# A change to a kernel

A Trainium2 kernel in raw Bass. Each change is traced through the code before it is run; then its result is given, and at the end why.

## The inputs

From the reference program:

~~~python
kernel_name = 'mk_metaformer_d1_conv_nchw96_r4_876c02'
~~~

The reference program's inputs, by name, type and shape:

~~~text
x: float32 [8, 24, 64, 64]
L0_ffn_W1: float32 [96, 24]
L0_ffn_b1: float32 [96]
L0_ffn_W2: float32 [24, 96]
L0_ffn_b2: float32 [24]
~~~

## The kernel

This version passes the check below. Lines that stand in the diff are not repeated here, as marked.

~~~python
# ... lines 1 to 5 stand in the diff
AX_X = mybir.AxisListType.X
AX_XY = mybir.AxisListType.XY
I32 = mybir.dt.int32
ACT = mybir.ActivationFunctionType
F32 = mybir.dt.float32
F16 = mybir.dt.float16
E5M2 = mybir.dt.float8e5
U16 = mybir.dt.uint16
BF16 = mybir.dt.bfloat16
P = 128
B, C, H, W = 8, 24, 64, 64
HIDDEN = 4 * C
HALVES = 2
PIX = B * H * W // P // HALVES
GROUPS = 4
GPIX = PIX // GROUPS
Q = 4
J = GPIX // Q
JP = J // 2
# ... lines 25 to 31 stand in the diff
S_MIN, S_MAX, ALPHA = 1, 5, 5.0
BASE_CUT = [0.5 + math.log(k / (8 - k)) / ALPHA for k in (1, 3, 5, 7)]
ADJ_CUT = [0.5 - math.log(3) / ALPHA, 0.5 + math.log(3) / ALPHA]
# ... lines 35 to 45 stand in the diff
            return ctx.enter_context(nc.sbuf_tensor(name, shape, dt))
        def pb(name, shape, dt):
# ... lines 48 to 57 stand in the diff
        mask1 = CST[0:CQ, P + PIX:P + PIX + Q]
        mask2 = CST[:, P + PIX + Q:P + PIX + Q + TILES * Q]
        w1f = sb("w1f", [CQ, HIDDEN], F32)
        w2f = sb("w2f", [P, TILES, C], F32)
        b1f = sb("b1f", [P, TILES], F32)
        b2f = sb("b2f", [P, CQ], F32)
        w1q = sb("w1q", [CQ, Q, HIDDEN], E5M2)
        w2q = sb("w2q", [P, TILES, C, Q], E5M2)
        b1e = sb("b1e", [P, TILES], E5M2)
        b2e = sb("b2e", [P, CQ], E5M2)
# ... lines 68 to 73 stand in the diff
        vinv = sb("vinv", [P, PIX], F32)
        xg = sb("xg", [P, HALVES, PIX], F32)
        quad = sb("quad", [P, QUAD], F32)
        peak = sb("peak", [QUAD, P], F32)
        peak1 = sb("peak1", [QUAD, 1], F32)
        uneven = sb("uneven", [QUAD, 1], I32)
        quad_t = sb("quad_t", [P, QUAD], F32)
        quad_r = sb("quad_r", [P, 1], F32)
        spread = sb("spread", [P, QUAD], F32)
        turned = sb("turned", [P, PIX], F32)
        pad_a = sb("pad_a", [P, 2, W + 2], F32)
        pad_b = sb("pad_b", [P, 2, W + 2], F32)
        flat_a = sb("flat_a", [P, 2, W], F32)
        flat_b = sb("flat_b", [P, 2, W], F32)
        root = sb("root", [P, 2, W], F32)
        rng = sb("rng", [P, 1], F32)
        rinv = sb("rinv", [P, 1], F32)
        quarter = sb("quarter", [P, 4], F32)
        base = sb("base", [P, 4], F32)
# ... lines 93 to 301 stand in the diff
            def link(ins):
# ... lines 303 to 325 stand in the diff
                step(nc.vector.tensor_copy(quad_t[:], quad_r[:].broadcast_to([P, QUAD])))
                step(nc.vector.transpose(spread[:], quad_t[:]))
            def to_columns(step, out, rows):
                step(nc.vector.transpose(turned[:], rows))
                step(nc.vector.tensor_copy(out.rearrange("p k (i r) -> p r k i", r=2),
                                           turned[:].rearrange("p (r k i) -> p r k i", r=2, k=2)))
            def to_rows(step, out, columns):
                step(nc.vector.tensor_copy(turned[:].rearrange("p (r k i) -> p r k i", r=2, k=2),
                                           columns.rearrange("p k (i r) -> p r k i", r=2)))
                step(nc.vector.transpose(out, turned[:]))
            def visit_factor(step, h, v):
                step(nc.vector.tensor_scalar(vinv[:], v, EPS_V, None, ALU.add))
                step(nc.vector.reciprocal(vinv[:], vinv[:]))
                step(nc.vector.tensor_tensor(fac[:, h], v, vinv[:], ALU.mult))
            def uneven_visits(h):
                done = [0]
                def step(ins):
                    done[0] += 1
                    ins.then_inc(s_gen[h], 1)
                    dve.wait_ge(s_gen[h], done[0])
                tt, ts, stt = nc.vector.tensor_tensor, nc.vector.tensor_scalar, nc.vector.scalar_tensor_tensor
                for buf in (pad_a, pad_b):
                    step(nc.vector.memset(buf[:], 0.0))
                step(ts(pad_a[:, :, 1:W + 1], xg[:, h].rearrange("p (r w) -> p r w", r=2), 1.0 / C, None, ALU.mult))
                step(tt(flat_a[:], pad_a[:, :, 0:W], pad_a[:, :, 2:W + 2], ALU.subtract))
                step(stt(flat_b[:], pad_a[:, :, 1:W + 1], 2.0, pad_a[:, :, 0:W], ALU.mult, ALU.add))
                step(tt(flat_b[:], flat_b[:], pad_a[:, :, 2:W + 2], ALU.add))
                to_columns(step, pad_a[:, :, 1:H + 1], flat_a[:].rearrange("p r w -> p (r w)"))
                to_columns(step, pad_b[:, :, 1:H + 1], flat_b[:].rearrange("p r w -> p (r w)"))
                step(nc.vector.memset(pad_a[:, :, 0:1], 0.0))
                step(stt(flat_a[:], pad_a[:, :, 1:H + 1], 2.0, pad_a[:, :, 0:H], ALU.mult, ALU.add))
                step(tt(flat_a[:], flat_a[:], pad_a[:, :, 2:H + 2], ALU.add))
                step(tt(flat_b[:], pad_b[:, :, 0:H], pad_b[:, :, 2:H + 2], ALU.subtract))
                step(tt(flat_a[:], flat_a[:], flat_a[:], ALU.mult))
                step(tt(flat_b[:], flat_b[:], flat_b[:], ALU.mult))
                step(tt(flat_a[:], flat_a[:], flat_b[:], ALU.add))
                step(ts(flat_a[:], flat_a[:], EPS_MAG, None, ALU.add))
                step(nc.vector.tensor_single_scalar(root[:].bitcast(I32), flat_a[:].bitcast(I32), 1,
                                                    ALU.logical_shift_right))
                step(ts(root[:].bitcast(I32), root[:].bitcast(I32), float(0x1FBD1E00), None, ALU.add))
                for _ in range(NEWTON):
                    step(nc.vector.reciprocal(flat_b[:], root[:]))
                    step(tt(flat_b[:], flat_b[:], flat_a[:], ALU.mult))
                    step(tt(root[:], root[:], flat_b[:], ALU.add))
                    step(ts(root[:], root[:], 0.5, None, ALU.mult))
                step(nc.vector.tensor_reduce(quad[:, 0:1], root[:], AX_XY, ALU.max))
                step(nc.vector.tensor_reduce(quad[:, 1:2], root[:], AX_XY, ALU.min))
                step(ts(quad[:, 1:2], quad[:, 1:2], -1.0, None, ALU.mult))
                image_spread(step, ALU.max)
                step(tt(rng[:], spread[:, 0:1], spread[:, 1:2], ALU.add))
                step(ts(rinv[:], rng[:], EPS_MAG, None, ALU.add))
                step(nc.vector.reciprocal(rinv[:], rinv[:]))
                step(ts(rng[:], rng[:], 0.0, None, ALU.is_gt))
                step(tt(rinv[:], rinv[:], rng[:], ALU.mult))
                step(nc.vector.memset(pad_a[:], 0.0))
                step(ts(pad_a[:, :, 1:H + 1], root[:], spread[:, 1:2], rinv[:], ALU.add, ALU.mult))
                step(nc.vector.tensor_reduce(quad[:, 0:4].rearrange("p (k l) -> p k l", k=2),
                                             pad_a[:, :, 1:H + 1].rearrange("p k (l i) -> p k l i", l=2),
                                             AX_X, ALU.add))
                image_spread(step, ALU.add)
                step(nc.vector.memset(quad[:], 0.0))
                step(ts(quarter[:].rearrange("p (l k) -> p l k", l=2), spread[:, 0:4].rearrange("p (k l) -> p l k", k=2),
                        4.0 / (H * W), None, ALU.mult))
                step(ts(base[:], quarter[:], BASE_CUT[0], 1.0, ALU.is_lt, ALU.add))
                for cut, op in zip(BASE_CUT[1:], (ALU.is_le, ALU.is_lt, ALU.is_le)):
                    step(stt(base[:], quarter[:], cut, base[:], op, ALU.add))
                step(tt(flat_a[:], pad_a[:, :, 0:H], pad_a[:, :, 1:H + 1], ALU.add))
                step(tt(flat_a[:], flat_a[:], pad_a[:, :, 2:H + 2], ALU.add))
                step(nc.vector.memset(pad_b[:], 0.0))
                to_rows(step, flat_b[:].rearrange("p r w -> p (r w)"), flat_a[:])
                step(nc.vector.tensor_copy(pad_b[:, :, 1:W + 1], flat_b[:]))
                step(tt(flat_a[:], pad_b[:, :, 0:W], pad_b[:, :, 1:W + 1], ALU.add))
                step(tt(flat_a[:], flat_a[:], pad_b[:, :, 2:W + 2], ALU.add))
                step(ts(flat_a[:], flat_a[:], 1.0 / 9.0, None, ALU.mult))
                step(ts(flat_b[:], flat_a[:], ADJ_CUT[0], -1.0, ALU.is_lt, ALU.mult))
                step(stt(flat_b[:], flat_a[:], ADJ_CUT[1], flat_b[:], ALU.is_gt, ALU.add))
                to_columns(step, flat_a[:], flat_b[:].rearrange("p r w -> p (r w)"))
                for d, adj in enumerate((flat_b, flat_b, flat_a, flat_a)):
                    walk = stride[:, :, 2 * d:2 * d + 2].rearrange("p l k -> p k l")
                    if d % 2:
                        walk = walk[:, :, ::-1]
                    step(ts(walk, adj[:], base[:, d:d + 1], float(S_MIN), ALU.add, ALU.max))
                step(ts(stride[:], stride[:], float(S_MAX), None, ALU.min))
                step(nc.vector.memset(left[:], 0.0))
                at = done[0]
                with dve.Fori(0, W) as pos:
                    dve.wait_ge(s_gen[h], 2 * pos + at)
                    stt(hit[:, bass.ds(pos, 1), :], left[:], 0.0, stride[:, bass.ds(pos, 1), :],
                        ALU.is_equal, ALU.mult).then_inc(s_gen[h], 1)
                    dve.wait_ge(s_gen[h], 2 * pos + at + 1)
                    stt(left[:], left[:], -1.0, hit[:, bass.ds(pos, 1), :], ALU.add, ALU.add).then_inc(s_gen[h], 1)
                done[0] += 2 * W
                dve.wait_ge(s_gen[h], done[0])
                step(ts(hit[:], hit[:], 0.0, None, ALU.is_gt))
                way = [hit[:, :, 2 * d:2 * d + 2].rearrange("p l k -> p k l") for d in range(4)]
                step(tt(flat_a[:], way[2], way[3][:, :, ::-1], ALU.add))
                to_rows(step, flat_b[:].rearrange("p r w -> p (r w)"), flat_a[:])
# ... lines 423 to 483 stand in the diff
            link(nc.vector.tensor_copy(b2q[:], b2e[:]))
            nc.vector.tensor_tensor(w1q[:], w1f[:, None, :].broadcast_to([CQ, Q, HIDDEN]),
                                    mask1[:, :, None].broadcast_to([CQ, Q, HIDDEN]), ALU.mult, saturate=False)
            for t in range(TILES):
                last = nc.vector.tensor_tensor(w2q[:, t], w2f[:, t, :, None].broadcast_to([P, C, Q]),
# ... lines 489 to 521 stand in the diff
    i = np.arange(H)
    hits = (i % 4 == 0).astype(np.float32) + ((H - 1 - i) % 4 == 0)
    v = hits[:, None] + hits[None, :]
    v = np.tile(v.reshape(32, PIX), (4, 1))
    mask1 = np.zeros((P, Q), np.float32)
    mask1[:CQ] = np.arange(CQ)[:, None] % Q == np.arange(Q)
    rows = np.arange(TILES)[None, :] * P + np.arange(P)[:, None]
    mask2 = (rows[:, :, None] // HIDDEN == np.arange(Q)).reshape(P, TILES * Q)
    return np.concatenate([ident, v, mask1, mask2], axis=1).astype(np.float32)
def kernel(x, L0_ffn_W1, L0_ffn_b1, L0_ffn_W2, L0_ffn_b2):
# ... lines 532 to 540 stand in the diff
        "in_w2": np.ascontiguousarray(np.tile(np.asarray(L0_ffn_W2).T, (Q, 1)).reshape(TILES, P, C).transpose(1, 0, 2)),
        "in_b2": np.ascontiguousarray(np.tile(np.repeat(np.asarray(L0_ffn_b2), Q), (P, 1))),
    }
# ... lines 544 to 551 stand in the diff
~~~

## The check

Each version is built for the chip and then run in the instruction-level simulator with its race detector on. The run must end, and the outputs must be finite and agree with the reference within bounds. A version can fail by a data race, a semaphore race, a deadlock, NaN or inf, wrong values, a read of memory that it has not written, or a refusal by the build. The simulator fills memory that was never written with NaN and refuses most reads of bytes that still belong to an earlier tile.

## Change 1, to the kernel above

~~~diff
--- before.py
+++ after.py
@@ -1,5 +1,6 @@
 import math
 from contextlib import ExitStack
+from types import SimpleNamespace
 import concourse.bass as bass
 from concourse import mybir
 ALU = mybir.AluOpType
@@ -25,7 +26,11 @@
 CQ = C * Q
 TILES = Q * HIDDEN // P
 NG = HALVES * GROUPS
-SLABS = 4
+UNITS = 4
+UG = NG // UNITS
+UPIX = PIX * HALVES // UNITS
+SLABS = 2
+CB = 2
 CS = C // SLABS
 QUAD = 32
 QUADS = P // QUAD
@@ -35,11 +40,15 @@
 NEWTON = 4
 EPS_MAG = 1e-6
 EPS_V = 1e-6
-FLAT = -1.0
+FLAT = 8e-7
 EPS_LN_C = 1e-6
 EPS_LN_T = 1e-5
 NY = 3
 NH = 2
+NZ = 2
+WARM = 10
+ADD_ON_VECTOR = [6, 7]
+ADD_ON_POOL = [n for n in range(NG) if n not in ADD_ON_VECTOR]
 def metaformer_block(nc, x, consts, w1, b1, w2, b2, out):
     with ExitStack() as ctx:
         def sb(name, shape, dt):
@@ -48,10 +57,10 @@
             return ctx.enter_context(nc.psum_tensor(name, shape, dt))
         def sem(name):
             return ctx.enter_context(nc.semaphore(name))
-        X = sb("X", [P, HALVES, GROUPS, C, GPIX], F32)
-        D = sb("D", [P, HALVES, GROUPS, C, GPIX], F32)
-        X2 = sb("X2", [P, HALVES, GROUPS, C, GPIX], F32)
-        SQ = sb("SQ", [P, SLABS, GROUPS, CS * GPIX], F32)
+        X = sb("X", [P, NG, C, GPIX], F32)
+        D = sb("D", [P, NG, C, GPIX], F32)
+        F = sb("F", [P, NG, C, GPIX], F32)
+        SQ = sb("SQ", [P, SLABS, UG, CS * GPIX], F32)
         CST = sb("CST", [P, consts.shape[1]], F32)
         ident = CST[:, 0:P]
         v_flat = CST[:, P:P + PIX]
@@ -68,6 +77,8 @@
         b1q = sb("b1q", [P, TILES], F32)
         b2q = sb("b2q", [P, CQ], F16)
         identq = sb("identq", [P, P], BF16)
+        warm = sb("warm", [P, 512], BF16)
+        eps0 = sb("eps0", [P, 1], F32)
         epsc = sb("epsc", [P, 1], F32)
         epst = sb("epst", [P, 1], F32)
         fac = sb("fac", [P, HALVES, PIX], F32)
@@ -93,209 +104,254 @@
         stride = sb("stride", [P, W, 8], F32)
         hit = sb("hit", [P, W, 8], F32)
         left = sb("left", [P, 1, 8], F32)
-        m = sb("m", [P, HALVES, PIX], F32)
-        res = sb("res", [P, HALVES, PIX], F32)
-        var = sb("var", [P, HALVES, PIX], F32)
-        std = sb("std", [P, HALVES, PIX], F32)
-        r = sb("r", [P, HALVES, PIX], F32)
-        a = sb("a", [P, HALVES, PIX], F32)
-        k = sb("k", [P, HALVES, PIX], F32)
-        k2 = sb("k2", [P, HALVES, PIX], F32)
-        std2 = sb("std2", [P, HALVES, PIX], F32)
-        g = sb("g", [P, HALVES, PIX], F32)
+        m = sb("m", [P, UNITS, UPIX], F32)
+        xsum = sb("xsum", [P, UNITS, UPIX], F32)
+        res = sb("res", [P, UNITS, UPIX], F32)
+        var = sb("var", [P, UNITS, UPIX], F32)
+        std = sb("std", [P, UNITS, UPIX], F32)
+        r = sb("r", [P, UNITS, UPIX], F32)
+        a = sb("a", [P, UNITS, UPIX], F32)
+        k = sb("k", [P, UNITS, UPIX], F32)
+        k2 = sb("k2", [P, UNITS, UPIX], F32)
+        std2 = sb("std2", [P, UNITS, UPIX], F32)
+        g = sb("g", [P, UNITS, UPIX], F32)
         XQ = sb("XQ", [P, 2, JP, CQ, 2], E5M2)
         XT = sb("XT", [CQ, 2, JP * P], BF16)
         Y16 = sb("Y16", [P, NY, J * P], F16)
         H16 = sb("H16", [P, NH, J * P], F16)
         HQ = sb("HQ", [P, 2, TILES, J * P], U16)
         Z1 = sb("Z1", [P, 2, J, CQ], F16)
-        Z2 = sb("Z2", [P, 2, J, CQ], F16)
+        Z2 = sb("Z2", [P, NZ, J, CQ], F16)
         pH = pb("pH", [P, 2, J * P], F32)
         pT = pb("pT", [P, JP * P], BF16)
         pY = pb("pY", [P, 2, 512], F32)
-        pS = pb("pS", [P, HALVES, 2, PIX], F32)
-        s_x = [[sem(f"s_x{h}{i}") for i in range(SLABS)] for h in range(HALVES)]
+        pS = pb("pS", [P, 2, UG, CB, GPIX], F32)
+        s_x = [[sem(f"s_x{u}{i}") for i in range(SLABS)] for u in range(UNITS)]
         s_cst = sem("s_cst")
         s_w = sem("s_w")
-        s_out = sem("s_out")
         s_idq = sem("s_idq")
         s_wq = sem("s_wq")
+        s_warm = sem("s_warm")
         s_eps = sem("s_eps")
         s_sum = sem("s_sum")
+        s_mean = sem("s_mean")
         s_d = sem("s_d")
         s_sq = sem("s_sq")
+        s_ssq = sem("s_ssq")
         s_var = sem("s_var")
-        s_vc = sem("s_vc")
         s_std = sem("s_std")
-        s_a = sem("s_a")
-        s_v2 = sem("s_v2")
-        s_std2 = sem("s_std2")
-        s_x2 = sem("s_x2")
-        s_ad = sem("s_ad")
-        s_xq = sem("s_xq")
-        s_t = sem("s_t")
-        s_xt = sem("s_xt")
-        s_h = sem("s_h")
-        s_y16 = sem("s_y16")
-        s_h16 = sem("s_h16")
-        s_hq = sem("s_hq")
-        s_y = sem("s_y")
-        s_z1 = sem("s_z1")
-        s_z2 = sem("s_z2")
-        s_res = sem("s_res")
+        s_flag = sem("s_flag")
         s_link = sem("s_link")
+        s_again = sem("s_again")
         s_gen = [sem(f"s_gen{h}") for h in range(HALVES)]
+        def pass_semaphores(i):
+            return SimpleNamespace(
+                a=sem(f"s_a{i}"), v2=sem(f"s_v2{i}"), std2=sem(f"s_std2{i}"), g=sem(f"s_g{i}"),
+                ad=sem(f"s_ad{i}"), xad=[sem(f"s_xad{i}{n}") for n in range(NG)],
+                xq=sem(f"s_xq{i}"), t=sem(f"s_t{i}"), xt=sem(f"s_xt{i}"), h=sem(f"s_h{i}"),
+                y16=sem(f"s_y16{i}"), h16=sem(f"s_h16{i}"), hq=sem(f"s_hq{i}"),
+                y=sem(f"s_y{i}"), z1=sem(f"s_z1{i}"), z2=sem(f"s_z2{i}"),
+                res=sem(f"s_res{i}"), resv=sem(f"s_resv{i}"), out=sem(f"s_out{i}"))
+        flat_pass, uneven_pass = pass_semaphores(0), pass_semaphores(1)
+        def is_uneven(eng):
+            eng.wait_ge(s_flag, 1)
+            return eng.value_load(uneven[0:1, :]) != 0
+        def result_ready(eng, s, n):
+            if n in ADD_ON_VECTOR:
+                eng.wait_ge(s.resv, ADD_ON_VECTOR.index(n) + 1)
+            else:
+                eng.wait_ge(s.res, ADD_ON_POOL.index(n) + 1)
         block = ctx.enter_context(nc.Block())
         @block.sync
         def _(sp):
-            for h in range(HALVES):
+            def store(s):
+                for n in range(NG):
+                    result_ready(sp, s, n)
+                    sp.dma_start(out[n], F[:, n]).then_inc(s.out, 16)
+            sp.dma_start(CST[:, 0:P], consts[:, 0:P]).then_inc(s_cst, 16)
+            for u in range(UNITS):
                 for i in range(SLABS):
-                    sp.dma_start(X[:, h, :, i * CS:(i + 1) * CS, :],
-                                 x[h, :, :, i * CS:(i + 1) * CS, :]).then_inc(s_x[h][i], 16)
-            for n in range(NG):
-                h, i = divmod(n, GROUPS)
-                sp.wait_ge(s_res, n + 1)
-                sp.dma_start(out[h, :, i], X2[:, h, i]).then_inc(s_out, 16)
-            sp.wait_ge(s_out, 16 * NG)
+                    sp.dma_start(X[:, u * UG:(u + 1) * UG, i * CS:(i + 1) * CS, :],
+                                 x[u * UG:(u + 1) * UG, :, i * CS:(i + 1) * CS, :].rearrange("n p c s -> p n (c s)")
+                                 ).then_inc(s_x[u][i], 16)
+            store(flat_pass)
+            uneven_map = is_uneven(sp)
+            sp.wait_ge(flat_pass.out, 16 * NG)
+            with sp.If(uneven_map):
+                store(uneven_pass)
+                sp.wait_ge(uneven_pass.out, 16 * NG)
         @block.gpsimd
         def _(pool):
+            def add_conv(s, n):
+                if n % UG == 0:
+                    pool.wait_ge(s.a, n // UG + 1)
+                pool.wait_ge(s_d, SLABS * (n // UG + 1))
+                au = a[:, n // UG].rearrange("p (g s) -> p g s", g=UG)[:, n % UG, None, :].broadcast_to([P, C, GPIX])
+                nc.gpsimd.tensor_tensor(F[:, n], D[:, n], au, ALU.mult).then_inc(s.ad, 1)
+                pool.wait_ge(s.ad, n + 1)
+                pool.dma_start(F[:, n], X[:, n], accum_op=ALU.add).then_inc(s.xad[n], 16)
+            def add_ffn(s, n):
+                pool.wait_ge(s.xad[n], 16)
+                pool.wait_ge(s.z2, n + 1)
+                fv = F[:, n].rearrange("p c (q j) -> p (c q) j", j=J)
+                nc.gpsimd.tensor_tensor(fv, fv, Z2[:, n % NZ].rearrange("p j k -> p k j"), ALU.add).then_inc(s.res, 1)
+            def residual(s):
+                for n in range(NG + 1):
+                    if n < NG:
+                        add_conv(s, n)
+                    if n >= 1 and n - 1 in ADD_ON_POOL:
+                        add_ffn(s, n - 1)
+            nc.gpsimd.memset(eps0[:], 1.0).then_inc(s_eps, 1)
             nc.gpsimd.memset(epsc[:], EPS_LN_C).then_inc(s_eps, 1)
             nc.gpsimd.memset(epst[:], EPS_LN_T).then_inc(s_eps, 1)
-            def add_conv(n):
-                h, i = divmod(n, GROUPS)
-                if i == 0:
-                    pool.wait_ge(s_a, h + 1)
-                ab = a[:, h, None, i * GPIX:(i + 1) * GPIX].broadcast_to([P, C, GPIX])
-                nc.gpsimd.tensor_tensor(X2[:, h, i], D[:, h, i], ab, ALU.mult).then_inc(s_ad, 1)
-                pool.wait_ge(s_ad, n + 1)
-                nc.gpsimd.tensor_tensor(X2[:, h, i], X2[:, h, i], X[:, h, i], ALU.add).then_inc(s_x2, 1)
-            def add_ffn(n):
-                h, i = divmod(n, GROUPS)
-                pool.wait_ge(s_x2, n + 1)
-                pool.wait_ge(s_z2, n + 1)
-                x2v = X2[:, h, i].rearrange("p c (q j) -> p (c q) j", j=J)
-                zv = Z2[:, n % 2].rearrange("p j k -> p k j")
-                nc.gpsimd.tensor_tensor(x2v, x2v, zv, ALU.add).then_inc(s_res, 1)
-            for n in range(NG):
-                add_conv(n)
-                if n >= 1:
-                    add_ffn(n - 1)
-            add_ffn(NG - 1)
+            residual(flat_pass)
+            uneven_map = is_uneven(pool)
+            with pool.If(uneven_map):
+                pool.wait_ge(flat_pass.out, 16 * NG)
+                residual(uneven_pass)
         @block.scalar
         def _(act):
-            act.dma_start(CST[:], consts).then_inc(s_cst, 16)
+            def square(u, i):
+                act.wait_ge(s_d, u * SLABS + i + 1)
+                if u >= 1:
+                    act.wait_ge(s_ssq, u)
+                nc.scalar.activation(SQ[:, i], D[:, u * UG:(u + 1) * UG, i * CS:(i + 1) * CS, :]
+                                     .rearrange("p g c s -> p g (c s)"), ACT.Square).then_inc(s_sq, 1)
+            def root(u):
+                act.wait_ge(s_var, u + 1)
+                nc.scalar.activation(std[:, u], var[:, u], ACT.Sqrt, bias=epsc[:], scale=1.0 / C).then_inc(s_std, 1)
+            def root2(s, u):
+                act.wait_ge(s.v2, u + 1)
+                nc.scalar.activation(std2[:, u], k2[:, u], ACT.Sqrt, bias=epst[:], scale=1.0 / C).then_inc(s.std2, 1)
+            def first_layer_out(s, u):
+                act.wait_ge(s.h, u + 1)
+                if u >= NY:
+                    act.wait_ge(s.h16, u - NY + 1)
+                nc.scalar.activation(Y16[:, u % NY], pH[:, u % 2], ACT.Copy).then_inc(s.y16, 1)
+            def second_layer_out(s, n):
+                act.wait_ge(s.y, n + 1)
+                if n >= 2:
+                    act.wait_ge(s.z2, n - 1)
+                nc.scalar.activation(Z1[:, n % 2].rearrange("p (a j) k -> p a (j k)", a=2),
+                                     pY[:, :, 0:J // 2 * CQ], ACT.Copy).then_inc(s.z1, 1)
+            def groups(s, first):
+                if first:
+                    for i in range(SLABS):
+                        square(0, i)
+                    root(0)
+                root2(s, 0)
+                for n in range(NG):
+                    u = n // UG
+                    for t in range(TILES):
+                        if u + 1 < UNITS and n % UG == 1 and t == 0 and first:
+                            root(u + 1)
+                        first_layer_out(s, n * TILES + t)
+                        if u + 1 < UNITS and n % UG == 1 and t == 0:
+                            root2(s, u + 1)
+                        if t == 0 and n >= 1:
+                            second_layer_out(s, n - 1)
+                        if u + 1 < UNITS:
+                            if first and n % UG == 0 and t >= 1:
+                                square(u + 1, t - 1)
+                second_layer_out(s, NG - 1)
             act.dma_start(w1f[:], w1).then_inc(s_w, 16)
             act.dma_start(w2f[:], w2).then_inc(s_w, 16)
             act.dma_start(b1f[:], b1).then_inc(s_w, 16)
             act.dma_start(b2f[:], b2).then_inc(s_w, 16)
-            def square(h, i):
-                act.wait_ge(s_d, h * SLABS + i + 1)
-                if h >= 1:
-                    act.wait_ge(s_var, h)
-                nc.scalar.activation(SQ[:, i], D[:, h, :, i * CS:(i + 1) * CS, :].rearrange("p g c s -> p g (c s)"),
-                                     ACT.Square).then_inc(s_sq, 1)
-            def roots(h):
-                act.wait_ge(s_vc, h + 1)
-                if h == 0:
-                    act.wait_ge(s_eps, 2)
-                nc.scalar.activation(std[:, h], var[:, h], ACT.Sqrt, bias=epsc[:], scale=1.0 / C).then_inc(s_std, 1)
-                act.wait_ge(s_v2, h + 1)
-                nc.scalar.activation(std2[:, h], k2[:, h], ACT.Sqrt, bias=epst[:], scale=1.0 / C).then_inc(s_std2, 1)
-            def first_layer_out(u):
-                act.wait_ge(s_h, u + 1)
-                if u >= NY:
-                    act.wait_ge(s_h16, u - NY + 1)
-                nc.scalar.activation(Y16[:, u % NY], pH[:, u % 2], ACT.Copy).then_inc(s_y16, 1)
-            def second_layer_out(n):
-                act.wait_ge(s_y, n + 1)
-                if n >= 2:
-                    act.wait_ge(s_z2, n - 1)
-                nc.scalar.activation(Z1[:, n % 2].rearrange("p (a j) k -> p a (j k)", a=2),
-                                     pY[:, :, 0:J // 2 * CQ], ACT.Copy).then_inc(s_z1, 1)
-            for i in range(SLABS):
-                square(0, i)
-            roots(0)
-            for n in range(NG):
-                for t in range(TILES):
-                    first_layer_out(n * TILES + t)
-                    if t == 1 and n >= 1:
-                        second_layer_out(n - 1)
-                    if n == 0 and t >= 1 or n == 1 and t <= 1:
-                        square(1, (n * TILES + t) - 1)
-                    if n == 2 and t == 1:
-                        roots(1)
-            second_layer_out(NG - 1)
+            act.dma_start(CST[:, P:], consts[:, P:]).then_inc(s_w, 16)
+            act.wait_ge(s_eps, 3)
+            nc.scalar.activation(eps0[:], eps0[:], ACT.Sqrt)
+            groups(flat_pass, True)
+            uneven_map = is_uneven(act)
+            with act.If(uneven_map):
+                groups(uneven_pass, False)
         @block.tensor
         def _(pe):
-            def channel_sum(h, i):
-                pe.wait_ge(s_x[h][i], 16)
-                for c in range(i * CS, (i + 1) * CS):
-                    last = nc.tensor.matmul(pS[:, h, 0], ident, X[:, h, :, c, :],
-                                            start=(c == 0), stop=(c == C - 1))
+            def channel_sum(u, i):
+                pe.wait_ge(s_x[u][i], 16)
+                if u >= 1:
+                    pe.wait_ge(s_var, u)
+                for c in range(i * CS, (i + 1) * CS, CB):
+                    last = nc.tensor.matmul(pS[:, 0], ident, X[:, u * UG:(u + 1) * UG, c:c + CB, :],
+                                            start=(c == 0), stop=(c == C - CB))
                 if i == SLABS - 1:
                     last.then_inc(s_sum, 1)
-            def square_sum(h, i):
-                pe.wait_ge(s_sq, h * SLABS + i + 1)
-                for c in range(CS):
-                    last = nc.tensor.matmul(pS[:, h, 1], ident, SQ[:, i, :, c * GPIX:(c + 1) * GPIX],
-                                            start=(i == 0 and c == 0), stop=(i == SLABS - 1 and c == CS - 1))
+            def square_sum(u, i):
+                pe.wait_ge(s_sq, u * SLABS + i + 1)
+                if i == 0:
+                    pe.wait_ge(s_mean, u + 1)
+                for c in range(0, CS, CB):
+                    last = nc.tensor.matmul(pS[:, 1], ident, SQ[:, i, :, c * GPIX:(c + CB) * GPIX],
+                                            start=(i == 0 and c == 0), stop=(i == SLABS - 1 and c == CS - CB))
                 if i == SLABS - 1:
-                    last.then_inc(s_var, 1)
-            def transpose_group(n):
-                pe.wait_ge(s_xq, n + 1)
+                    last.then_inc(s_ssq, 1)
+            def transpose_group(s, n):
+                pe.wait_ge(s.xq, n + 1)
                 if n >= 1:
-                    pe.wait_ge(s_xt, n)
+                    pe.wait_ge(s.xt, n)
                 for j in range(JP):
                     last = nc.tensor.transpose(pT[0:CQ, j * P:(j + 1) * P],
                                                XQ[:, n % 2, j].rearrange("p k b -> p (k b)").bitcast(BF16), identq[:])
-                last.then_inc(s_t, 1)
-            def first_layer(n, t):
+                last.then_inc(s.t, 1)
+            def first_layer(s, n, t):
                 u = n * TILES + t
                 if t == 0:
-                    pe.wait_ge(s_xt, n + 1)
+                    pe.wait_ge(s.xt, n + 1)
                 if u >= 2:
-                    pe.wait_ge(s_y16, u - 1)
+                    pe.wait_ge(s.y16, u - 1)
                 for b in range(2):
                     last = nc.tensor.matmul(pH[:, u % 2, b * 512:(b + 1) * 512],
                                             w1q[:].rearrange("k q n -> k (q n)")[:, t * P:(t + 1) * P],
                                             XT[:, n % 2].bitcast(E5M2)[:, b::2],
                                             start=True, stop=True)
-                last.then_inc(s_h, 1)
-            def second_layer(n):
-                pe.wait_ge(s_hq, (n + 1) * TILES)
+                last.then_inc(s.h, 1)
+            def second_layer(s, n):
+                pe.wait_ge(s.hq, (n + 1) * TILES)
                 if n >= 1:
-                    pe.wait_ge(s_z1, n)
+                    pe.wait_ge(s.z1, n)
                 for j in range(J):
                     for t in range(TILES):
                         last = nc.tensor.matmul(pY[:, j // (J // 2), j % (J // 2) * CQ:(j % (J // 2) + 1) * CQ],
                                                 HQ[:, n % 2, t, j * P:(j + 1) * P].bitcast(E5M2)[:, 0::2],
                                                 w2q[:, t].rearrange("p c q -> p (c q)"),
                                                 start=(t == 0), stop=(t == TILES - 1))
-                last.then_inc(s_y, 1)
+                last.then_inc(s.y, 1)
+            def groups(s, first):
+                if first:
+                    for i in range(SLABS):
+                        channel_sum(0, i)
+                    for i in range(SLABS):
+                        square_sum(0, i)
+                    pe.wait_ge(s_idq, 1)
+                    pe.wait_ge(s_wq, 1)
+                    for i in range(SLABS):
+                        channel_sum(1, i)
+                transpose_group(s, 0)
+                for t in range(TILES):
+                    first_layer(s, 0, t)
+                for n in range(NG):
+                    u = n // UG
+                    if n + 1 < NG:
+                        transpose_group(s, n + 1)
+                        first_layer(s, n + 1, 0)
+                        first_layer(s, n + 1, 1)
+                    second_layer(s, n)
+                    if first and n % UG == 0 and u + 1 < UNITS:
+                        for i in range(SLABS):
+                            square_sum(u + 1, i)
+                    if n + 1 < NG:
+                        first_layer(s, n + 1, 2)
+                    if first and n % UG == 1 and u + 2 < UNITS:
+                        for i in range(SLABS):
+                            channel_sum(u + 2, i)
+            pe.wait_ge(s_warm, 1)
+            for i in range(WARM):
+                nc.tensor.matmul(pY[:, i % 2], warm[:, 0:P], warm[:], start=True, stop=True)
             pe.wait_ge(s_cst, 16)
-            for i in range(SLABS):
-                channel_sum(0, i)
-            for i in range(SLABS):
-                square_sum(0, i)
-            pe.wait_ge(s_vc, 1)
-            for i in range(SLABS):
-                channel_sum(1, i)
-            pe.wait_ge(s_idq, 1)
-            pe.wait_ge(s_wq, 1)
-            transpose_group(0)
-            for t in range(TILES):
-                first_layer(0, t)
-            for n in range(NG):
-                if n + 1 < NG:
-                    transpose_group(n + 1)
-                    first_layer(n + 1, 0)
-                    first_layer(n + 1, 1)
-                second_layer(n)
-                if n + 1 < NG:
-                    first_layer(n + 1, 2)
-                if n == 1:
-                    for i in range(SLABS):
-                        square_sum(1, i)
+            groups(flat_pass, True)
+            uneven_map = is_uneven(pe)
+            with pe.If(uneven_map):
+                groups(uneven_pass, False)
         @block.vector
         def _(dve):
             count = [0]
@@ -303,23 +359,32 @@
                 count[0] += 1
                 ins.then_inc(s_link, 1)
                 dve.wait_ge(s_link, count[0])
-            def mean(h):
-                dve.wait_ge(s_sum, h + 1)
-                link(nc.vector.tensor_scalar(m[:, h], pS[:, h, 0], 1.0 / C, None, ALU.mult))
-                nc.vector.scalar_tensor_tensor(res[:, h], m[:, h], -float(C), pS[:, h, 0], ALU.mult, ALU.add)
-            def centre(h, i):
-                mb = m[:, h].rearrange("p (g s) -> p g s", g=GROUPS)[:, :, None, :].broadcast_to([P, GROUPS, CS, GPIX])
-                nc.vector.tensor_tensor(D[:, h, :, i * CS:(i + 1) * CS, :], X[:, h, :, i * CS:(i + 1) * CS, :],
+            def mean(u):
+                dve.wait_ge(s_sum, u + 1)
+                nc.vector.tensor_reduce(xsum[:, u], pS[:, 0].rearrange("p g c s -> p g s c"),
+                                        AX_X, ALU.add).then_inc(s_mean, 1)
+                dve.wait_ge(s_mean, u + 1)
+                link(nc.vector.tensor_scalar(m[:, u], xsum[:, u], 1.0 / C, None, ALU.mult))
+            def centre(u, i):
+                mb = m[:, u].rearrange("p (g s) -> p g s", g=UG)[:, :, None, :].broadcast_to([P, UG, CS, GPIX])
+                nc.vector.tensor_tensor(D[:, u * UG:(u + 1) * UG, i * CS:(i + 1) * CS, :],
+                                        X[:, u * UG:(u + 1) * UG, i * CS:(i + 1) * CS, :],
                                         mb, ALU.subtract).then_inc(s_d, 1)
-            def flat_check(h):
-                link(nc.vector.tensor_tensor(xg[:, h], res[:, h], r[:, h], ALU.mult))
-                link(nc.vector.tensor_reduce(quad[:, 0:1], xg[:, h], AX_X, ALU.max, apply_absolute_value=True))
+            def unevenness(u):
+                xu = xg[:, u // 2, u % 2 * UPIX:(u % 2 + 1) * UPIX]
+                link(nc.vector.scalar_tensor_tensor(res[:, u], m[:, u], -float(C), xsum[:, u], ALU.mult, ALU.add))
+                link(nc.vector.tensor_tensor(xu, res[:, u], r[:, u], ALU.mult))
+                link(nc.vector.tensor_reduce(quad[:, u:u + 1], xu, AX_X, ALU.max, apply_absolute_value=True))
+            def flag():
                 for q in range(QUADS):
-                    last = nc.vector.transpose(peak[0:QUAD, q * QUAD:(q + 1) * QUAD], quad[q * QUAD:(q + 1) * QUAD, :])
+                    last = nc.vector.transpose(peak[:, q * QUAD:(q + 1) * QUAD], quad[q * QUAD:(q + 1) * QUAD, :])
                 link(last)
-                link(nc.vector.tensor_reduce(peak1[0:1, :], peak[0:1, :], AX_X, ALU.max))
-                link(nc.vector.tensor_scalar(uneven[0:1, :], peak1[0:1, :], C * FLAT, None, ALU.is_gt))
-                return dve.value_load(uneven[0:1, :])
+                link(nc.vector.tensor_reduce(peak1[:], peak[:], AX_X, ALU.max))
+                link(nc.vector.memset(peak[:], 0.0))
+                link(nc.vector.tensor_copy(peak[:, 0:1], peak1[:]))
+                link(nc.vector.transpose(peak[:, QUAD:2 * QUAD], peak[:, 0:QUAD]))
+                link(nc.vector.tensor_reduce(peak1[:], peak[:, QUAD:2 * QUAD], AX_X, ALU.max))
+                nc.vector.tensor_scalar(uneven[0:1, :], peak1[0:1, :], C * FLAT, None, ALU.is_gt).then_inc(s_flag, 1)
             def image_spread(step, op):
                 step(nc.vector.transpose(quad_t[:], quad[:]))
                 step(nc.vector.tensor_reduce(quad_r[:], quad_t[:], AX_X, op))
@@ -423,61 +488,112 @@
                 step(tt(flat_b[:], flat_b[:], way[0], ALU.add))
                 step(tt(flat_b[:], flat_b[:], way[1][:, :, ::-1], ALU.add))
                 visit_factor(step, h, flat_b[:].rearrange("p r w -> p (r w)"))
-            def factors(h):
-                dve.wait_ge(s_var, h + 1)
-                nc.vector.tensor_copy(var[:, h], pS[:, h, 1]).then_inc(s_vc, 1)
-                dve.wait_ge(s_std, h + 1)
-                link(nc.vector.reciprocal(r[:, h], std[:, h]))
-                uneven_map = flat_check(h)
-                with dve.If(uneven_map != 0):
-                    uneven_visits(h)
-                nc.vector.tensor_tensor(a[:, h], fac[:, h], r[:, h], ALU.mult).then_inc(s_a, 1)
-                dve.wait_ge(s_a, h + 1)
-                link(nc.vector.tensor_scalar(k[:, h], a[:, h], 1.0, None, ALU.add))
-                link(nc.vector.tensor_tensor(g[:, h], k[:, h], k[:, h], ALU.mult))
-                nc.vector.tensor_tensor(k2[:, h], g[:, h], var[:, h], ALU.mult).then_inc(s_v2, 1)
-            def factors2(h):
-                dve.wait_ge(s_std2, h + 1)
-                link(nc.vector.reciprocal(res[:, h], std2[:, h]))
-                link(nc.vector.tensor_tensor(g[:, h], k[:, h], res[:, h], ALU.mult))
-            def quantize(n):
-                h, i = divmod(n, GROUPS)
+            def inverse_std(u):
+                dve.wait_ge(s_ssq, u + 1)
+                nc.vector.tensor_reduce(var[:, u], pS[:, 1].rearrange("p g c s -> p g s c"),
+                                        AX_X, ALU.add).then_inc(s_var, 1)
+                dve.wait_ge(s_std, u + 1)
+                link(nc.vector.reciprocal(r[:, u], std[:, u]))
+            def factors(s, chain, u):
+                fu = fac[:, u // 2, u % 2 * UPIX:(u % 2 + 1) * UPIX]
+                nc.vector.tensor_tensor(a[:, u], fu, r[:, u], ALU.mult).then_inc(s.a, 1)
+                dve.wait_ge(s.a, u + 1)
+                chain(nc.vector.tensor_scalar(k[:, u], a[:, u], 1.0, None, ALU.add))
+                chain(nc.vector.tensor_tensor(k2[:, u], k[:, u], k[:, u], ALU.mult))
+                nc.vector.tensor_tensor(k2[:, u], k2[:, u], var[:, u], ALU.mult).then_inc(s.v2, 1)
+            def factors2(s, chain, u):
+                dve.wait_ge(s.std2, u + 1)
+                chain(nc.vector.reciprocal(std2[:, u], std2[:, u]))
+                nc.vector.tensor_tensor(g[:, u], k[:, u], std2[:, u], ALU.mult).then_inc(s.g, 1)
+                dve.wait_ge(s.g, u + 1)
+            def quantize(s, n):
+                u, i = divmod(n, UG)
                 if n >= 2:
-                    dve.wait_ge(s_t, n - 1)
-                dv = D[:, h, i].rearrange("p c (k j) -> p c k j", j=JP)
-                gv = g[:, h, i * GPIX:(i + 1) * GPIX].rearrange("p (k j) -> p k j", j=JP)[:, None].broadcast_to([P, C, 2 * Q, JP])
+                    dve.wait_ge(s.t, n - 1)
+                dv = D[:, n].rearrange("p c (k j) -> p c k j", j=JP)
+                gv = g[:, u, i * GPIX:(i + 1) * GPIX].rearrange("p (k j) -> p k j", j=JP)[:, None].broadcast_to([P, C, 2 * Q, JP])
                 ov = XQ[:, n % 2].rearrange("p j (c q) b -> p c (q b) j", q=Q)
-                nc.vector.tensor_tensor(ov, dv, gv, ALU.mult, saturate=False).then_inc(s_xq, 1)
-            def transposed_out(n):
-                dve.wait_ge(s_t, n + 1)
+                nc.vector.tensor_tensor(ov, dv, gv, ALU.mult, saturate=False).then_inc(s.xq, 1)
+            def transposed_out(s, n):
+                dve.wait_ge(s.t, n + 1)
                 if n >= 2:
-                    dve.wait_ge(s_h, (n - 1) * TILES)
-                nc.vector.tensor_copy(XT[:, n % 2], pT[0:CQ]).then_inc(s_xt, 1)
-            def bias_relu(u):
-                dve.wait_ge(s_y16, u + 1)
+                    dve.wait_ge(s.h, (n - 1) * TILES)
+                nc.vector.tensor_copy(XT[:, n % 2], pT[0:CQ]).then_inc(s.xt, 1)
+            def bias_relu(s, u):
+                dve.wait_ge(s.y16, u + 1)
                 if u >= NH:
-                    dve.wait_ge(s_hq, u - NH + 1)
+                    dve.wait_ge(s.hq, u - NH + 1)
                 nc.vector.tensor_scalar(H16[:, u % NH], Y16[:, u % NY], b1q[:, u % TILES:u % TILES + 1], 0.0,
-                                        ALU.add, ALU.max).then_inc(s_h16, 1)
-            def quantize_hidden(u):
+                                        ALU.add, ALU.max).then_inc(s.h16, 1)
+            def quantize_hidden(s, u):
                 n, t = divmod(u, TILES)
-                dve.wait_ge(s_h16, u + 1)
+                dve.wait_ge(s.h16, u + 1)
                 if n >= 2:
-                    dve.wait_ge(s_y, n - 1)
+                    dve.wait_ge(s.y, n - 1)
                 nc.vector.tensor_scalar(HQ[:, n % 2, t], H16[:, u % NH].bitcast(U16), 1.0 / 256, None,
-                                        ALU.mult).then_inc(s_hq, 1)
-            def second_bias(n):
-                dve.wait_ge(s_z1, n + 1)
-                if n >= 2:
-                    dve.wait_ge(s_res, n - 1)
-                nc.vector.tensor_tensor(Z2[:, n % 2], Z1[:, n % 2], b2q[:, None, :].broadcast_to([P, J, CQ]),
-                                        ALU.add).then_inc(s_z2, 1)
+                                        ALU.mult).then_inc(s.hq, 1)
+            def second_bias(s, n):
+                dve.wait_ge(s.z1, n + 1)
+                if n >= NZ:
+                    result_ready(dve, s, n - NZ)
+                nc.vector.tensor_tensor(Z2[:, n % NZ], Z1[:, n % 2], b2q[:, None, :].broadcast_to([P, J, CQ]),
+                                        ALU.add).then_inc(s.z2, 1)
+                if n in ADD_ON_VECTOR:
+                    dve.wait_ge(s.z2, n + 1)
+                    dve.wait_ge(s.xad[n], 16)
+                    fv = F[:, n].rearrange("p c (q j) -> p (c q) j", j=J)
+                    nc.vector.tensor_tensor(fv, fv, Z2[:, n % NZ].rearrange("p j k -> p k j"),
+                                            ALU.add).then_inc(s.resv, 1)
+            def groups(s, chain, first):
+                if first:
+                    inverse_std(0)
+                factors(s, chain, 0)
+                factors2(s, chain, 0)
+                quantize(s, 0)
+                quantize(s, 1)
+                transposed_out(s, 0)
+                if first:
+                    unevenness(0)
+                    mean(1)
+                for n in range(NG):
+                    u = n // UG
+                    stats = u + 1 < UNITS
+                    for t in range(TILES):
+                        if first and stats and n % UG == 0 and t < SLABS:
+                            centre(u + 1, t)
+                        if stats and n % UG == 1 and t == 0:
+                            if first:
+                                inverse_std(u + 1)
+                            factors(s, chain, u + 1)
+                        bias_relu(s, n * TILES + t)
+                        quantize_hidden(s, n * TILES + t)
+                        if t == 0:
+                            if stats and n % UG == 1:
+                                factors2(s, chain, u + 1)
+                                quantize(s, n + 1)
+                            if n + 1 < NG:
+                                transposed_out(s, n + 1)
+                            if n >= 1:
+                                second_bias(s, n - 1)
+                        if t == 1 and n % UG == 1 and stats:
+                            quantize(s, n + 2)
+                    if first and n % UG == 1 and stats:
+                        unevenness(u + 1)
+                        if u + 2 < UNITS:
+                            mean(u + 2)
+                    if first and n == NG - 2:
+                        flag()
+                second_bias(s, NG - 1)
+            nc.vector.memset(warm[:], 0.0).then_inc(s_warm, 1)
             dve.wait_ge(s_cst, 16)
             nc.vector.tensor_copy(identq[:], ident).then_inc(s_idq, 1)
             link(nc.vector.memset(quad[:], 0.0))
+            mean(0)
+            for i in range(SLABS):
+                centre(0, i)
+            dve.wait_ge(s_w, 80)
             for h in range(HALVES):
                 visit_factor(link, h, v_flat)
-            dve.wait_ge(s_w, 64)
             link(nc.vector.tensor_copy(b1e[:], b1f[:], saturate=False))
             link(nc.vector.tensor_copy(b2e[:], b2f[:], saturate=False))
             link(nc.vector.tensor_copy(b1q[:], b1e[:]))
@@ -489,33 +605,20 @@
                                                mask2[:, None, t * Q:(t + 1) * Q].broadcast_to([P, C, Q]), ALU.mult,
                                                saturate=False)
             last.then_inc(s_wq, 1)
-            mean(0)
-            for i in range(SLABS):
-                centre(0, i)
-            factors(0)
-            factors2(0)
-            quantize(0)
-            mean(1)
-            transposed_out(0)
-            quantize(1)
-            for n in range(NG):
-                for t in range(TILES):
-                    u = n * TILES + t
-                    bias_relu(u)
-                    quantize_hidden(u)
-                    if t == 0 and n + 1 < NG:
-                        transposed_out(n + 1)
-                    if n == 0 or n == 1 and t == 0:
-                        centre(1, u)
-                    if n == 2 and t == 1:
-                        factors(1)
-                    if n == 2 and t == 2:
-                        factors2(1)
-                if n + 2 < NG:
-                    quantize(n + 2)
-                if n >= 1:
-                    second_bias(n - 1)
-            second_bias(NG - 1)
+            groups(flat_pass, link, True)
+            uneven_map = is_uneven(dve)
+            with dve.If(uneven_map):
+                dve.wait_ge(flat_pass.ad, NG)
+                for n in range(NG):
+                    result_ready(dve, flat_pass, n)
+                for h in range(HALVES):
+                    uneven_visits(h)
+                again = [0]
+                def chain(ins):
+                    again[0] += 1
+                    ins.then_inc(s_again, 1)
+                    dve.wait_ge(s_again, again[0])
+                groups(uneven_pass, chain, False)
 def constants():
     import numpy as np
     ident = np.eye(P, dtype=np.float32)
@@ -532,9 +635,9 @@
     import numpy as np
     import concourse.bacc as bacc
     from concourse.bass_utils import run_bass_kernel_spmd
-    xs = np.asarray(x).reshape(HALVES, 4, C, 32, GROUPS, GPIX).transpose(0, 1, 3, 4, 2, 5)
+    xs = np.asarray(x).reshape(HALVES, 4, C, 32, GROUPS, GPIX).transpose(0, 4, 1, 3, 2, 5)
     arrays = {
-        "in_x": np.ascontiguousarray(xs.reshape(HALVES, P, GROUPS, C, GPIX)),
+        "in_x": np.ascontiguousarray(xs.reshape(NG, P, C, GPIX)),
         "in_consts": constants(),
         "in_w1": np.ascontiguousarray(np.repeat(np.asarray(L0_ffn_W1).T, Q, axis=0)),
         "in_b1": np.ascontiguousarray(np.tile(np.asarray(L0_ffn_b1), Q).reshape(TILES, P).T),
@@ -544,8 +647,8 @@
     nc = bacc.Bacc("TRN2", target_bir_lowering=False, num_devices=1)
     args = [nc.dram_tensor(name, a.shape, mybir.dt.from_np(a.dtype), kind="ExternalInput").ap()
             for name, a in arrays.items()]
-    out = nc.dram_tensor("out", (HALVES, P, GROUPS, C, GPIX), F32, kind="ExternalOutput").ap()
+    out = nc.dram_tensor("out", (NG, P, C, GPIX), F32, kind="ExternalOutput").ap()
     metaformer_block(nc, *args, out)
     got = run_bass_kernel_spmd(nc, [arrays], core_ids=[0]).results[0]["out"]
-    got = got.reshape(HALVES, 4, 32, GROUPS, C, GPIX).transpose(0, 1, 4, 2, 3, 5)
+    got = got.reshape(HALVES, GROUPS, 4, 32, C, GPIX).transpose(0, 2, 4, 3, 1, 5)
     return np.ascontiguousarray(got.reshape(B, C, H, W))
~~~

### Trace

1. Hunks in the diff's order.
   - Imports and constants: UNITS=4, UG=2, UPIX=64, SLABS=2, CB=2, CS=12, FLAT from -1.0 to 8e-7; ADD_ON_VECTOR=[6,7], pool 0..5.
   - Buffers: X, D, F become [P,8,24,32]; SQ shrinks; `warm`, `eps0`, `xsum` are new; statistics are per unit; pS becomes [P,2,2,2,32].
   - Semaphores: two sets from `pass_semaphores`, plus s_mean, s_ssq, s_flag, s_warm, s_again; `s_vc` is gone.
   - SP: `ident` DMA, 8 input slabs, stores, conditional second stores.
   - Pool: multiply, accumulating DMA, then the FFN add for 0..5.
   - ACT, PE, DVE: reordered loops and a conditional second pass.
   - Host: layout (NG,P,C,GPIX), and its inverse.

2. Layout. Pixels per partition are 128 per half, GPIX=32, J=8, JP=4. The input transpose (0,4,1,3,2,5) gives (half, group, 4, 32, C, GPIX), which is NG=8 by P=128. The output transpose (0,2,4,3,1,5) returns (half, 4, C, 32, group, GPIX). Unit u covers groups 2u and 2u+1; `fac[:, u // 2, u % 2 * UPIX:...]` addresses pixels 0..63 or 64..127 of the half. These agree.

3. Constants. SP loads `CST[:, 0:P]` with s_cst 16; PE and DVE use only `ident` after 16. ACT loads `CST[:, P:]` as a fifth s_w DMA; DVE waits 80 = 5·16 before `v_flat`, masks and biases. An intermediate total means nothing for shared DMA semaphores, as the Trainium skill (DMA: Bandwidth & Descriptors) states, but only the full total is waited for. `eps0`, `epsc`, `epst` give s_eps 3, which ACT awaits first. `warm` is zeroed before s_warm. No unwritten read here.

4. PSUM. pH takes 8 KiB, pT 1 KiB, pY 4 KiB, pS 1 KiB. Can the two sums in pS disturb each other? Both share a bank, and a starting matmul clears written bits over the bank (PSUM page of the skill). PE order is channel_sum(0), square_sum(0), channel_sum(1), then square_sum(1) at n=0, channel_sum(2) at n=1, square_sum(2) at n=2, channel_sum(3) at n=3, square_sum(3) at n=4. Each group runs to its stop before the next starts. Twelve matmuls of CB=2 channels each accumulate, and DVE reduces the remaining axis c of 2.

5. Can PE write pS while DVE reads it? channel_sum(u) waits `s_var` ≥ u, the completion of the previous variance read; square_sum(u) waits `s_mean` ≥ u+1, the completion of the sum read. `unevenness` now reads `xsum` in SBUF. Those waits replace s_vc fully.

6. SQ reuse: square(u≥1) waits `s_ssq` ≥ u. D: centre(1,0) brings s_d to 3 and square(1,0) waits 3. DVE's quantize(2) has no direct s_d wait, but it follows s_std, which follows s_var, s_ssq, s_sq and ACT's s_d wait. The same-engine read is ordered.

7. Deadlock on first trips. DVE n=0: centre(1,0), bias_relu(0), transposed_out(1) wanting t=2. PE reaches that after first_layer(0,2), which wants y16 ≥ 1; ACT supplies it. PE's second_layer(0) wants hq 3, given by DVE n=0; square_sum(1) wants s_sq 4, given by ACT at n=0, t=2. DVE n=1, t=0 waits s_ssq 2, issues s_var 2; ACT's root(1) precedes first_layer_out(3), so s_std 2 arrives, then v2, then y16=4, then std2. quantize(2) then yields xq=3 for PE's transpose_group(2). second_bias(0) gets z1=1.

8. Middle: after n=1, mean(2) waits s_sum 3. PE gets there through first_layer(2,2), u=8, y16 ≥ 7; ACT at n=2 produces y16=7 needing h16 ≥ 4, already done. Last: n=5 runs unit 3's variance after square_sum(3) at n=4; unevenness(3) precedes flag() at n=6. Quantize order is 0,1,2,3,...,7, matching PE.

9. Pool order is conv 0, conv 1, ffn 0, conv 2, and so on. conv(2) wants a ≥ 2 and s_d ≥ 4, both issued before second_bias(0) or soon after. second_bias(5) at n=6 wants res ≥ 4, which is ffn(3) after conv(4), whose a ≥ 3 came at n=3. second_bias(7) wants res ≥ 6 from ffn(5). Conv(6) needs a ≥ 4, set at n=5. No cycle.

10. Is the accumulating DMA raced? Pool waits `s.ad` ≥ n+1 before issuing into F[:, n]; each group has its own `xad[n]`, and both the Pool add and the DVE add (6,7) wait 16. The stores wait res or resv, indexed 1 and 2 for 6 and 7. The skill's DMA page allows accumulation only on the GpSimd path, which is where it is issued. F is FP32, as is X.

11. Flag. `quad` was zeroed, columns 0..3 hold the units' maxima. Four transposes fill `peak`, a row maximum gives peak1, the second transpose puts 32 values into row 0 of columns 32..63, and row 0's maximum is global. All engines wait s_flag 1 before value_load. With ordinary normalised data the residual is about 1e-6 against 24·8e-7 = 1.92e-5, so the flat pass stands.

12. Is the flat constant the right answer then? A zero map gives quarter 0: base 1+1+1+1+1=5, adjustment -1, stride 4, which matches the host's `i % 4 == 0` table. A mean deviation under 8e-7 moves Sobel magnitudes too little to cross 0.11. Values agree.

13. Second pass, if entered: DVE waits ad 8 and all results before touching fac and a; Pool waits flat out 128 before rewriting F; separate semaphores start at zero. Ordered too.

14. Operand shapes. The input DMA has destination [P,2,12,32] and source "p n (c s)" [P,2,384]; the reduce writes [P,64] from [P,2,32,2]. Element order and counts agree. Whether the builder compares shapes strictly is not visible; the old matmuls already paired [P,128] with [P,4,32]. This remains open rather than a shown fault. The semaphores (about 80) fit in 256.

15. Weighing: no race, cycle or unwritten read was found. The riskiest new access is the DMA add into F, closed by `pool.wait_ge(s.ad, n + 1)` and the `s.xad[n]` waits. The residual doubt is a shape refusal by the build. The forecast is a pass.

Verdict before the run: it passes the check (chance of passing: 77 in 100).

### Result

The version passed the check.

## Why change 1 passed

A near version deadlocked:

~~~text
DeadlockException: Deadlock detected!
simulate(): machine quiescent with 17 timeline(s) still parked — deadlock:
  core 0 I-117: parked on SemWait { wait: SyncWait { sync_type: semaphore, id: 147, ant_name: Some("s_z20"), wait_mode: sem_ge_imm, wait_value: Some(1), wait_reg: None }, receive_overhead_ns: 35 }
  core 0 I-1349: parked on SemWait { wait: SyncWait { sync_type: semaphore, id: 117, ant_name: Some("s_ssq"), wait_mode: sem_ge_imm, wait_value: Some(2), wait_reg: None }, receive_overhead_ns: 7 }
[cut]
~~~

From that version to this one:

~~~diff
--- before.py
+++ after.py
@@ -47,4 +47,5 @@
 NH = 2
 NZ = 2
+WARM = 10
 ADD_ON_VECTOR = [6, 7]
 ADD_ON_POOL = [n for n in range(NG) if n not in ADD_ON_VECTOR]
@@ -77,4 +78,5 @@
         b2q = sb("b2q", [P, CQ], F16)
         identq = sb("identq", [P, P], BF16)
+        warm = sb("warm", [P, 512], BF16)
         eps0 = sb("eps0", [P, 1], F32)
         epsc = sb("epsc", [P, 1], F32)
@@ -130,4 +132,5 @@
         s_idq = sem("s_idq")
         s_wq = sem("s_wq")
+        s_warm = sem("s_warm")
         s_eps = sem("s_eps")
         s_sum = sem("s_sum")
@@ -334,12 +337,15 @@
                         first_layer(s, n + 1, 1)
                     second_layer(s, n)
-                    if n + 1 < NG:
-                        first_layer(s, n + 1, 2)
                     if first and n % UG == 0 and u + 1 < UNITS:
                         for i in range(SLABS):
                             square_sum(u + 1, i)
+                    if n + 1 < NG:
+                        first_layer(s, n + 1, 2)
                     if first and n % UG == 1 and u + 2 < UNITS:
                         for i in range(SLABS):
                             channel_sum(u + 2, i)
+            pe.wait_ge(s_warm, 1)
+            for i in range(WARM):
+                nc.tensor.matmul(pY[:, i % 2], warm[:, 0:P], warm[:], start=True, stop=True)
             pe.wait_ge(s_cst, 16)
             groups(flat_pass, True)
@@ -579,7 +585,11 @@
                         flag()
                 second_bias(s, NG - 1)
+            nc.vector.memset(warm[:], 0.0).then_inc(s_warm, 1)
             dve.wait_ge(s_cst, 16)
             nc.vector.tensor_copy(identq[:], ident).then_inc(s_idq, 1)
             link(nc.vector.memset(quad[:], 0.0))
+            mean(0)
+            for i in range(SLABS):
+                centre(0, i)
             dve.wait_ge(s_w, 80)
             for h in range(HALVES):
@@ -596,7 +606,4 @@
                                                saturate=False)
             last.then_inc(s_wq, 1)
-            mean(0)
-            for i in range(SLABS):
-                centre(0, i)
             groups(flat_pass, link, True)
             uneven_map = is_uneven(dve)
~~~

The tightest place is PE's issue order at n=0. `first_layer(s, 1, 2)` has u=5 and waits `s.y16` ≥ 4. The fourth `y16` comes from ACT's `first_layer_out(s, 3)`, which stands behind `root(1)`. That waits `s_var` ≥ 2, which DVE's `inverse_std(1)` gives only after `s_ssq` ≥ 2, and `square_sum(1)` raises `s_ssq` to 2. In this version the loop over `square_sum(u + 1, i)` stands before `first_layer(s, n + 1, 2)`, and its own waits are met earlier: `s_sq` 3 and 4 from ACT at n=0, `s_mean` 2 from `mean(1)`.

The near version had the two in the other order, which closes a ring: PE on `y16`, ACT on `s_var`, DVE on `s_ssq`, and the sum behind PE's wait. The message shows `s_ssq` parked at 2, DVE's wait. The park on `s_z20` at 1 is likely Pool's `add_ffn(0)`, a follower: `second_bias(0)` lies behind `inverse_std(1)`. PE's and ACT's parks are likely in the cut part.

The rule comes from the code: each engine's stream stops at an unmet wait. The warm-up matmuls and the moved `mean(0)` are not links of this ring.

On a chip. No chip run of this version is shown, and a pass in the simulator leaves that open.

The trace in hindsight. The forecast was right. Step 7 decided it, and its counts recount correctly: `s_sq` 4, `s_ssq` 2, `root(1)` ahead of `first_layer_out(3)`. It left out PE's `first_layer(1, 2)`, which wants `y16` ≥ 4, so it never named the order of `square_sum(1)` before that call as what keeps the ring open. The pass shows that the build took the shapes step 14 doubted; how strictly it compares shapes stays open. Step 11's residual of "about 1e-6" is a guess from no printed data, and no printed run shows whether step 13's second pass was entered.

To carry over. When PE work is reordered among statistics and layer matmuls, follow each wait through the other engines' program order, and check that the matmul which ends the chain is issued before the PE wait which begins it.
